# A change to a kernel

A Trainium2 kernel in raw Bass. Each change is traced through the code before it is run; then its result is given, and at the end why.

## The inputs

From the reference program:

~~~python
kernel_name = 'mk_perceiver_d2_seqx_r2_989c77'
~~~

The reference program's inputs, by name, type and shape:

~~~text
x: float32 [1, 512, 512]
ctx_1024: float32 [1, 8192, 512]
L0_xattn_W_Q: float32 [512, 512]
L0_xattn_b_Q: float32 [512]
L0_xattn_W_K: float32 [512, 512]
L0_xattn_b_K: float32 [512]
L0_xattn_W_V: float32 [512, 512]
L0_xattn_b_V: float32 [512]
L0_xattn_W_O: float32 [512, 512]
L0_xattn_b_O: float32 [512]
L0_attn_W_in: float32 [512, 512]
L0_attn_Kx: float32 [256, 1, 3]
L0_attn_Kz: float32 [256, 1, 3]
L0_attn_W_xproj: float32 [48, 256]
L0_attn_W_dt: float32 [256, 32]
L0_attn_b_dt: float32 [256]
L0_attn_A_log: float32 [256, 8]
L0_attn_D: float32 [256]
L0_attn_W_out: float32 [512, 512]
L0_ffn_wg: float32 [512, 8]
L0_ffn_W1: float32 [8, 512, 2048]
L0_ffn_b1: float32 [8, 2048]
L0_ffn_W2: float32 [8, 2048, 512]
L0_ffn_b2: float32 [8, 512]
L1_xattn_in_proj_weight: float32 [1536, 512]
L1_xattn_in_proj_bias: float32 [1536]
L1_xattn_out_w: float32 [512, 512]
L1_xattn_out_b: float32 [512]
L1_attn_Wq: float32 [512, 512]
L1_attn_Wk: float32 [512, 512]
L1_attn_Wv: float32 [512, 512]
L1_attn_Wb: float32 [512, 4]
L1_attn_conv_q: float32 [4, 512]
L1_attn_conv_k: float32 [4, 512]
L1_attn_conv_v: float32 [4, 512]
L1_attn_g_rms: float32 [128]
L1_attn_Wo: float32 [512, 512]
L1_attn_ln_g: float32 [512]
L1_attn_ln_b: float32 [512]
L1_ffn_router_w: float32 [8, 512]
L1_ffn_router_b: float32 [8]
L1_ffn_gate_w: float32 [8, 2048, 512]
L1_ffn_up_w: float32 [8, 2048, 512]
L1_ffn_down_w: float32 [8, 512, 2048]
~~~

## The kernel

This version passes the check below. Parts that the changes do not touch are left out, as marked.

~~~python
from contextlib import ExitStack, contextmanager
import concourse.bass as bass
from concourse import mybir
F32 = mybir.dt.float32
F32R = mybir.dt.float32r
I32 = mybir.dt.int32
U32 = mybir.dt.uint32
ALU = mybir.AluOpType
ACT = mybir.ActivationFunctionType
X = mybir.AxisListType.X
P = 128
TOK, D = 512, 512
TT, KD = TOK // P, D // P
KEYS = 8192
CHUNK = 512
NCHUNK = KEYS // CHUNK
KT = KEYS // P
HEADS, DH = 16, 32
EPS = 1e-5
INNER, DSTATE, DTRANK = 256, 8, 32
DHEADS = 4
CONV = 4
EXPERTS, FF = 8, 2048
CAPACITY = int(TOK / EXPERTS * 1.25) + 1
FT = FF // P
FB = FF // 512
LEVELS = 7
TILES1 = (2 * TOK + EXPERTS * (P - 1)) // P
class Mark:
    def __init__(self, lane, n):
        self.lane, self.n, self.terms = lane, n, list(lane.terms)
class Lane:
    def __init__(self, nc, ctx, name, unit=1):
        self.sem = ctx.enter_context(nc.semaphore(name))
        self.name, self.unit, self.n, self.terms = name, unit, 0, []
    def did(self, instruction):
        instruction.then_inc(self.sem, self.unit)
        self.n += self.unit
        return Mark(self, self.n)
    def now(self, open_steps=0):
        return Mark(self, self.n - open_steps * self.unit)
def wait(engine, *marks):
    for m in marks:
        value = m.n
        for register, per_turn in m.terms:
            value = register * per_turn + value
        engine.wait_ge(m.lane.sem, value)
class Core:
    def __init__(self, nc, ctx):
        self.nc, self.ctx = nc, ctx
        self.pe, self.act, self.dve, self.pool, self.sp = nc.tensor, nc.scalar, nc.vector, nc.gpsimd, nc.sync
        self.engines = [self.pe, self.act, self.dve, self.pool, self.sp]
        self.mm = Lane(nc, ctx, "pe_steps")
        self.ac = Lane(nc, ctx, "act_steps")
        self.ve = Lane(nc, ctx, "dve_steps")
        self.go = Lane(nc, ctx, "pool_steps")
        self.in_ = [Lane(nc, ctx, f"load_{k}", 16) for k in range(8)]
        self.q_in = [Lane(nc, ctx, f"load_q_{k}", 16) for k in range(2)]
        self.v_in = [Lane(nc, ctx, f"load_v_{k}", 16) for k in range(2)]
        self.out = [Lane(nc, ctx, f"store_{k}", 16) for k in range(8)]
        self.used = Lane(nc, ctx, "pieces_used")
        self.bias = Lane(nc, ctx, "load_biases", 16)
        self.lanes = [self.mm, self.ac, self.ve, self.go, self.used, self.bias, *self.q_in, *self.v_in, *self.in_, *self.out]
        self.const = {}
        for lane in self.lanes:
            self.sp.sem_inc(lane.sem, 64)
            lane.n = 64
        self.psum = ctx.enter_context(nc.psum_tensor("psum", [P, 8, 512], F32))
        self.bank = [self.psum[:, b, :] for b in range(8)]
    @contextmanager
    def loop(self, turns, steps):
        before = [lane.n for lane in self.lanes]
        with self.nc.Fori(0, turns) as turn:
            for lane, n in steps.items():
                lane.terms.append((turn, n * lane.unit))
            yield turn
            for lane in steps:
                lane.terms.pop()
        for lane, n in zip(self.lanes, before):
            made = steps.get(lane, 0) * lane.unit
            assert lane.n - n == made, (lane.name, (lane.n - n) // lane.unit, steps.get(lane, 0))
            lane.n = n + turns * made
    def barrier(self):
        for engine in self.engines:
            wait(engine, *[lane.now() for lane in self.lanes])
        self.nc.all_engine_barrier()
    def sb(self, stack, name, shape, dtype=F32):
        return stack.enter_context(self.nc.sbuf_tensor(name, shape, dtype))
def load(c, lane, to, source):
    return lane.did(c.sp.dma_start(to, source))
def project_context(c, A, S):
    with ExitStack() as st:
        wk = c.sb(st, "wk", [P, 2, KD, D])
        wv = c.sb(st, "wv", [P, 2, KD, D])
        bk = c.sb(st, "bk", [P, 2, KD])
        bv = c.sb(st, "bv", [P, 2, D])
        cx = c.sb(st, "cx", [P, 2, KD, CHUNK])
        kparts = c.sb(st, "kparts", [P, 4, 2, CHUNK], F32R)
        vrow = c.sb(st, "vrow", [P, 2, HEADS, CHUNK // P, DH])
        for l in range(2):
            load(c, c.in_[2], wk[:, l], A["wk"][l])
            load(c, c.in_[2], wv[:, l], A["wv"][l])
            load(c, c.in_[2], bk[:, l], A["bk"][l])
            load(c, c.in_[2], bv[:, l], A["bv"][l].partition_broadcast(P))
        weights = c.in_[2].now()
        wait(c.pe, weights)
        wait(c.act, weights)
        wait(c.dve, weights)
        unit = 0
        per_chunk = 2 * 4 + 2 * 4
        steps = {c.mm: 2 * per_chunk, c.ac: 2 * 8, c.ve: 2 * per_chunk, c.in_[0]: 1, c.in_[1]: 1,
                 **{c.out[s]: 2 * 2 * 2 for s in range(4)}, c.out[4]: 2, c.out[5]: 2}
        with c.loop(NCHUNK // 2, steps) as turn:
            for u in range(2):
                wait(c.sp, c.mm.now(per_chunk))
                load(c, c.in_[u], cx[:, u], A["ctx"][bass.ds((turn * 2 + u) * P, P), :].rearrange("p (k n) -> p k n", k=KD))
                wait(c.pe, c.in_[u].now())
                for l in range(2):
                    for b in range(KD):
                        bank = c.bank[unit % 8]
                        wait(c.pe, c.ve.now(7))
                        for k in range(KD):
                            last = c.pe.matmul(bank[:], wk[:, l, k, b * P:(b + 1) * P], cx[:, u, k, :], start=k == 0, stop=k == KD - 1)
                        made = c.mm.did(last)
                        slot = b
                        wait(c.act, made, c.out[slot].now())
                        high = c.ac.did(c.act.activation(kparts[:, slot, 0, :], bank[:], ACT.Identity, bias=bk[:, l, b:b + 1]))
                        wait(c.dve, high)
                        low = c.ve.did(c.dve.scalar_tensor_tensor(kparts[:, slot, 1, :], bank[:], bk[:, l, b:b + 1], kparts[:, slot, 0, :].bitcast(F32), ALU.add, ALU.subtract))
                        wait(c.sp, low)
                        for part in range(2):
                            c.out[slot].did(c.sp.dma_start(S["k"][l, part, b * P:(b + 1) * P, bass.ds((turn * 2 + u) * CHUNK, CHUNK)], kparts[:, slot, part, :].bitcast(F32)))
                        unit += 1
                    wait(c.dve, c.out[4 + l].now())
                    for t in range(CHUNK // P):
                        bank = c.bank[unit % 8]
                        wait(c.pe, c.ve.now(7))
                        for k in range(KD):
                            last = c.pe.matmul(bank[:], cx[:, u, k, t * P:(t + 1) * P], wv[:, l, k, :], start=k == 0, stop=k == KD - 1)
                        made = c.mm.did(last)
                        wait(c.dve, made)
                        c.ve.did(c.dve.tensor_tensor(vrow[:, l, :, t, :], bank[:].rearrange("p (h d) -> p h d", h=HEADS), bv[:, l, :].rearrange("p (h d) -> p h d", h=HEADS), ALU.add))
                        unit += 1
                    wait(c.sp, c.ve.now())
                    c.out[4 + l].did(c.sp.dma_start(
                        S["v"][l].rearrange("h p t d -> p h (t d)")[:, :, bass.ds((turn * 2 + u) * (CHUNK // P) * DH, CHUNK // P * DH)],
                        vrow[:, l].rearrange("p h t d -> p h (t d)")))
        c.barrier()
def normalize(c, st, x, name):
    xn = c.sb(st, name + "_rows", [P, TT, D])
    xt = c.sb(st, name + "_cols", [P, KD, TOK])
    stats = c.sb(st, name + "_stats", [P, TT, 6])
    mv = c.sb(st, name + "_mv", [P, TT, 2])
    std = c.sb(st, name + "_std", [P, TT, 2])
    for t in range(TT):
        m = c.ve.did(c.dve.bn_stats(stats[:, t, :], x[:, t, :]))
    wait(c.dve, m)
    for t in range(TT):
        m = c.ve.did(c.dve.bn_aggr(mv[:, t, :], stats[:, t, :]))
    wait(c.dve, m)
    m = c.ve.did(c.dve.tensor_scalar(std[:, :, 0], mv[:, :, 1], EPS, None, ALU.add))
    wait(c.act, m)
    m = c.ac.did(c.act.activation(std[:, :, 1], std[:, :, 0], ACT.Sqrt))
    wait(c.dve, m)
    m = c.ve.did(c.dve.reciprocal(std[:, :, 0], std[:, :, 1]))
    wait(c.dve, m)
    for t in range(TT):
        m = c.ve.did(c.dve.tensor_scalar(xn[:, t, :], x[:, t, :], mv[:, t, 0:1], std[:, t, 0:1], ALU.subtract, ALU.mult))
    wait(c.pe, m)
    to_columns(c, xt, xn)
    return xn, xt
def to_columns(c, xt, xn):
    for k in range(KD):
        for t in range(TT):
            last = c.pe.transpose(c.bank[k][:, t * P:(t + 1) * P], xn[:, t, k * P:(k + 1) * P], c.ident[:])
        m = c.mm.did(last)
        wait(c.act, m)
        c.ac.did(c.act.copy(xt[:, k, :], c.bank[k][:]))
def linear_t(c, bank, w, xt, b, kd=KD):
    for k in range(kd):
        last = c.pe.matmul(bank, w[:, k, b * P:(b + 1) * P], xt[:, k, :], start=k == 0, stop=k == kd - 1)
    return c.mm.did(last)
def add_rows(c, x, at, w, bias=None, kd=KD):
    for t in range(TT):
        for k in range(kd):
            last = c.pe.matmul(c.bank[t][:], at[:, k, t * P:(t + 1) * P], w[:, k, :], start=k == 0, stop=k == kd - 1)
        m = c.mm.did(last)
        wait(c.dve, m)
        m = c.ve.did(c.dve.tensor_tensor(x[:, t, :], c.bank[t][:], x[:, t, :], ALU.add))
        if bias is not None:
            wait(c.dve, m)
            c.ve.did(c.dve.tensor_tensor(x[:, t, :], x[:, t, :], bias, ALU.add))
def cross_attention(c, A, S, x, l):
    with ExitStack() as st:
        with ExitStack() as st2:
            wq = c.sb(st2, f"wq{l}", [P, KD, D])
            bq = c.sb(st2, f"bq{l}", [P, KD])
            qf = c.sb(st2, f"qf{l}", [P, KD, TOK])
            qparts = c.sb(st2, f"qparts{l}", [P, KD, 2, TOK], F32R)
            load(c, c.in_[0], wq[:], A["wq"][l])
            w_in = load(c, c.in_[0], bq[:], A["bq"][l])
            xn, xt = normalize(c, st2, x, f"ln_a{l}")
            wait(c.pe, c.ac.now(), w_in)
            wait(c.dve, w_in)
            for b in range(KD):
                m = linear_t(c, c.bank[b][:], wq, xt, b)
                wait(c.dve, m)
                m = c.ve.did(c.dve.tensor_scalar(qf[:, b, :], c.bank[b][:], bq[:, b:b + 1], DH ** -0.5, ALU.add, ALU.mult))
                wait(c.dve, m)
                m = c.ve.did(c.dve.tensor_copy(qparts[:, b, 0, :], qf[:, b, :]))
                wait(c.dve, m)
                m = c.ve.did(c.dve.tensor_tensor(qparts[:, b, 1, :], qf[:, b, :], qparts[:, b, 0, :].bitcast(F32), ALU.subtract))
                wait(c.sp, m)
                for part in range(2):
                    c.out[7].did(c.sp.dma_start(S["q"][l, part, b * P:(b + 1) * P, :], qparts[:, b, part, :].bitcast(F32)))
            c.barrier()
        KROWS = 3 * DH + 1
        QUADS, PARTS = KT // 4, 4
        PART = KEYS // PARTS
        ks = [c.sb(st, f"ks{l}_{s}", [KROWS, KEYS], F32R) for s in range(2)]
        qs = [c.sb(st, f"qs{l}_{s}", [KROWS, TOK], F32R) for s in range(2)]
        vs = [c.sb(st, f"vs{l}_{s}", [P, KT, DH]) for s in range(2)]
        pt = c.sb(st, f"pt{l}", [P, 8, TOK])
        run_max = c.sb(st, f"run_max{l}", [P, 2, TOK])
        col_max = c.sb(st, f"col_max{l}", [P, TT])
        partial = c.sb(st, f"partial{l}", [P, 2, TOK])
        total = c.sb(st, f"total{l}", [P, TT])
        rows = c.sb(st, f"head_rows{l}", [P, TT, D])
        wo = c.sb(st, f"wo{l}", [P, KD, D])
        bo = c.sb(st, f"bo{l}", [P, D])
        at = c.sb(st, f"heads{l}", [P, KD, TOK])
        P1_BANK, OUT_BANK, SUM_BANK = 3, 6, 7
        for s in range(2):
            c.ve.did(c.dve.tensor_copy(ks[s][3 * DH:KROWS, :], c.ones[3 * DH:KROWS, 0:1].to_broadcast([1, KEYS])))
        def load_k(h, s, part):
            for at, which in ((0, 0), (1, 1), (2, 0)):
                c.in_[4 * s + part].did(c.sp.dma_start(ks[s][at * DH:(at + 1) * DH, part * PART:(part + 1) * PART].bitcast(F32),
                                                       S["k"][l, which, bass.ds(h * DH, DH), part * PART:(part + 1) * PART]))
        def load_q(h, s):
            for at, which in ((0, 0), (1, 0), (2, 1)):
                c.q_in[s].did(c.sp.dma_start(qs[s][at * DH:(at + 1) * DH, :].bitcast(F32), S["q"][l, which, bass.ds(h * DH, DH), :]))
        def load_v(h, s):
            c.v_in[s].did(c.sp.dma_start(vs[s][:], S["v"][l].rearrange("h p t d -> (h p) (t d)")[bass.ds(h * P, P), :].rearrange("p (t d) -> p t d", d=DH)))
        def first_pass(s, t, read):
            bank = c.bank[P1_BANK + t % 3]
            if t % (KT // PARTS) == 0:
                wait(c.pe, c.in_[4 * s + t // (KT // PARTS)].now())
            wait(c.pe, read[-3])
            m = c.mm.did(c.pe.matmul(bank[:], ks[s][0:3 * DH, t * P:(t + 1) * P], qs[s][0:3 * DH, :], start=True, stop=True))
            wait(c.dve, m, read[-2])
            if t > 1:
                op = c.dve.tensor_tensor(run_max[:, t % 2, :], bank[:], run_max[:, t % 2, :], ALU.max)
            else:
                op = c.dve.tensor_copy(run_max[:, t % 2, :], bank[:])
            read.append(c.ve.did(op))
        def merge_maxima():
            wait(c.dve, c.ve.now())
            return c.ve.did(c.dve.tensor_tensor(run_max[:, 0, :], run_max[:, 0, :], run_max[:, 1, :], ALU.max))
        def shift_columns(merged):
            wait(c.pe, merged)
            for t in range(TT):
                last = c.pe.transpose(c.bank[P1_BANK][:, t * P:(t + 1) * P], run_max[:, 0, t * P:(t + 1) * P], c.ident[:])
            m = c.mm.did(last)
            wait(c.dve, m)
            return c.ve.did(c.dve.tensor_reduce(col_max[:], c.bank[P1_BANK][:].rearrange("p (t n) -> p t n", t=TT), X, ALU.max))
        def shift_row(s, columns):
            wait(c.pe, columns)
            for t in range(TT):
                last = c.pe.matmul(c.bank[P1_BANK + 1][3 * DH:KROWS, t * P:(t + 1) * P], col_max[:, t:t + 1], c.ident[:], start=True, stop=True)
            m = c.mm.did(last)
            wait(c.dve, m)
            return c.ve.did(c.dve.tensor_scalar(qs[s][3 * DH:KROWS, :], c.bank[P1_BANK + 1][3 * DH:KROWS, :], -1.0, None, ALU.mult))
        def second_pass(s, t, exps):
            wait(c.pe, exps[-3])
            bank = c.bank[(t + s) % 3]
            m = c.mm.did(c.pe.matmul(bank[:], ks[s][:, t * P:(t + 1) * P], qs[s][:], start=True, stop=True))
            wait(c.act, m)
            exps.append(c.ac.did(c.act.activation(pt[:, t % 8, :], bank[:], ACT.Exp)))
        def weigh(s, quad, exp_done, is_v):
            wait(c.pe, exp_done)
            bank = c.bank[OUT_BANK if is_v else SUM_BANK]
            for j in range(4):
                t = 4 * quad + j
                lhs = vs[s][:, t, :] if is_v else c.ones[:, 0:DH]
                last = c.pe.matmul(bank[j * DH:(j + 1) * DH, :], lhs, pt[:, t % 8, :], start=quad == 0, stop=quad == QUADS - 1)
            return c.mm.did(last)
        def weigh_last(s, exp_done):
            weigh(s, QUADS - 1, exp_done, True)
            return weigh(s, QUADS - 1, exp_done, False)
        def take_partials(weighed):
            wait(c.dve, weighed)
            c.ve.did(c.dve.tensor_copy(partial[:, 0, :], c.bank[OUT_BANK][:]))
            return c.ve.did(c.dve.tensor_copy(partial[:, 1, :], c.bank[SUM_BANK][:]))
        def finish_head(h, taken):
            wait(c.pe, taken)
            out, sums = c.bank[P1_BANK][:, 0:TT * DH], c.bank[P1_BANK][:, TT * DH:TT * DH + TT]
            for t in range(TT):
                c.pe.matmul(out[:, t * DH:(t + 1) * DH], partial[:, 0, t * P:(t + 1) * P], c.fold[:], start=True, stop=True)
                last = c.pe.matmul(sums[:, t:t + 1], partial[:, 1, t * P:(t + 1) * P], c.fold[:, 0:1], start=True, stop=True)
            m = c.mm.did(last)
            wait(c.dve, m)
            m = c.ve.did(c.dve.reciprocal(total[:], sums))
            wait(c.dve, m)
            return c.ve.did(c.dve.tensor_tensor(rows[:, :, bass.ds(h * DH, DH)], out.rearrange("p (t d) -> p t d", t=TT),
                                                total[:, :, None].to_broadcast([P, TT, DH]), ALU.mult))
        def head(h, s, has_previous=True, has_next=True, loads=True):
            n = 1 - s
            exps = [c.ac.now(1), c.ac.now(), c.ac.now()]
            last_exp = exps[-1]
            read, columns = [], None
            tiles = list(range(KT)) if has_next else []
            wait(c.pe, c.ve.now(), c.v_in[s].now())
            def next_tiles(count):
                for _ in range(min(count, len(tiles))):
                    first_pass(n, tiles.pop(0), read)
            for quad in range(QUADS):
                weighs = exps[-1]
                second_pass(s, 4 * quad, exps)
                if quad == 0:
                    for t in range(1, 4):
                        second_pass(s, t, exps)
                    if has_previous:
                        taken = take_partials(weigh_last(n, last_exp))
                    if has_next:
                        wait(c.sp, c.mm.now())
                        load_v(h + 1, n)
                    continue
# ... lines 328 to 337 left out
                if loads and (quad + 1) % (QUADS // PARTS) == 0:
                    wait(c.sp, c.mm.now())
                    load_k(h + 2, s, quad // (QUADS // PARTS))
                    if quad == QUADS - 1:
                        load_q(h + 2, s)
                if quad == 1:
                    if has_previous:
                        wait(c.pe, taken)
                    weigh(s, 0, weighs, True)
                    weigh(s, 0, weighs, False)
                    read += 3 * [finish_head(h - 1, taken) if has_previous else c.ve.now()]
                    if has_next:
# ... lines 350 to 353 left out
                if quad == QUADS - 1 and has_next:
                    shift_row(n, columns)
                weigh(s, quad - 1, weighs, False)
                if quad == QUADS - 2 and has_next:
                    columns = shift_columns(merged)
# ... lines 359 to 362 left out
        for s in range(2):
            for part in range(PARTS):
                load_k(s, s, part)
            load_q(s, s)
        load_v(0, 0)
        load(c, c.bias, wo[:], A["wo"][l])
        load(c, c.bias, bo[:], A["bo"][l].partition_broadcast(P))
        read = 3 * [c.ve.now()]
        wait(c.pe, c.q_in[0].now(), c.ve.now())
        for t in range(KT):
            first_pass(0, t, read)
        shift_row(0, shift_columns(merge_maxima()))
        head(0, 0, has_previous=False)
        steps = {c.mm: 2 * (KT + KT + 2 * QUADS + 1 + 2), c.ac: 2 * KT, c.ve: 2 * (2 + 2 + KT + 2 + 1),
                 c.v_in[0]: 1, c.v_in[1]: 1, c.q_in[0]: 3, c.q_in[1]: 3, **{lane: 3 for lane in c.in_}}
        PEELED = 4
        with c.loop((HEADS - PEELED) // 2, steps) as turn:
            for u in range(2):
                head(turn * 2 + 1 + u, 1 - u)
        head(HEADS - 3, 1)
        head(HEADS - 2, 0, loads=False)
        head(HEADS - 1, 1, has_next=False, loads=False)
        finish_head(HEADS - 1, take_partials(weigh_last(1, c.ac.now())))
        wait(c.pe, c.ve.now(), c.bias.now())
        wait(c.dve, c.bias.now())
        to_columns(c, at, rows)
        wait(c.pe, c.ac.now())
        add_rows(c, x, at, wo, bo[:])
        c.barrier()
def silu_conv(c, out, padded, taps, ntap, scratch):
    m = c.ve.did(c.dve.tensor_scalar(scratch, padded[:, 0:TOK], taps[:, 0:1], None, ALU.mult))
    for j in range(1, ntap):
        wait(c.dve, m)
        m = c.ve.did(c.dve.scalar_tensor_tensor(scratch, padded[:, j:j + TOK], taps[:, j:j + 1], scratch, ALU.mult, ALU.add))
    wait(c.act, m)
    return c.ac.did(c.act.activation(out, scratch, ACT.Silu))
def softplus(c, out, v, tmp):
    m = c.ve.did(c.dve.tensor_scalar(tmp, v, -1.0, None, ALU.mult))
    wait(c.dve, m)
    m = c.ve.did(c.dve.tensor_tensor(tmp, v, tmp, ALU.max))
    wait(c.act, m)
    m = c.ac.did(c.act.activation(tmp, tmp, ACT.Exp, scale=-1.0))
    wait(c.act, m)
    m = c.ac.did(c.act.activation(tmp, tmp, ACT.Ln, bias=1.0))
    wait(c.dve, m)
    return c.ve.did(c.dve.scalar_tensor_tensor(out, v, 0.0, tmp, ALU.max, ALU.add))
def selective_scan(c, A, x):
    CB = INNER // P
    with ExitStack() as st:
# ... lines 412 to 429 left out
        for to, name in ((w_in, "w_in"), (w_out, "w_out"), (w_x, "w_xproj"), (w_dt, "w_dt"), (chan, "chan")):
            m = load(c, c.in_[0], to[:], A[name])
        ready = m
        wait(c.dve, ready)
# ... lines 434 to 436 left out
        _, xt = normalize(c, st, x, "ln_s")
# ... lines 438 to 447 left out
        for bank, lo, n in ((4, 0, DTRANK), (5, DTRANK, DSTATE), (6, DTRANK + DSTATE, DSTATE)):
# ... lines 449 to 451 left out
        wait(c.act, m)
        m = c.ac.did(c.act.copy(dt_raw[:], c.bank[4][0:DTRANK, :]))
        c.ac.did(c.act.activation(bc[:, 0, :], c.bank[5][0:DSTATE, :], ACT.Tanh))
        c.ac.did(c.act.activation(bc[:, 1, :], c.bank[6][0:DSTATE, :], ACT.Tanh))
# ... lines 456 to 468 left out
        for s in range(DSTATE):
            for which, to in ((0, bterm), (1, cterm)):
# ... lines 471 to 473 left out
                wait(c.act, m)
                c.ac.did(c.act.copy(to[:, s, :], bank[:]))
        wait(c.act, c.ve.now())
        wait(c.dve, c.ac.now())
# ... lines 478 to 502 left out
def route(c, st, A, xt, l, wr, br):
# ... lines 504 to 527 left out
    wait(c.dve, m)
    return logits, best, hot
def ranks(c, st, l, chosen):
    rank = c.sb(st, f"rank{l}", [P, TT, EXPERTS])
# ... lines 532 to 537 left out
        last = c.pe.matmul(c.bank[6][:, 0:EXPERTS], c.ones[:], chosen[:, s, :], start=s == 0, stop=s == TT - 1)
# ... lines 539 to 542 left out
    wait(c.dve, m)
    return rank, count
def expert_tiles(c, st, A, x, xn, pos, gate, l, tiles, expert_of):
    n = f"moe{l}_"
# ... lines 547 to 566 left out
    mm_turn = 2 + FB + (0 if two else 0) + 1
    steps = {c.ve: ve_turn, c.ac: ac_turn, c.mm: mm_turn, used: pieces}
    for r in range(ring):
        steps[c.in_[r]] = pieces // ring
    if not two:
        steps[c.bias] = 2
    with c.loop(tiles, steps) as turn:
        expert = expert_of(turn)
        if not two:
            wait(c.sp, c.ac.now(), c.ve.now())
            load(c, c.bias, bias1[:], A[n + "b1"][bass.ds(expert * P, P), :])
            load(c, c.bias, bias2[:], A[n + "b2"][bass.ds(expert * P, P), :])
            biases = c.bias.now()
        arrived = []
        for w in range(pieces):
            slot = w % ring
            wait(c.sp, used.now(ring - 1 - w))
            arrived.append(load(c, c.in_[slot], piece[:, slot], A[n + "w"][bass.ds((expert * pieces + w) * P, P), :].rearrange("p (k n) -> p k n", k=KD)))
        wait(c.dve, c.mm.now(), c.ve.now())
        m = c.ve.did(c.dve.tensor_scalar(slots[:], slots[:], float(P), None, ALU.add))
# ... lines 587 to 597 left out
        for t in range(TT):
            last = c.pe.transpose(c.bank[4][:, t * P:(t + 1) * P], selw[:, t, :], c.ident[:])
        made = c.mm.did(last)
        for k in range(KD):
            for t in range(TT):
                last = c.pe.matmul(c.bank[5][:, k * P:(k + 1) * P], xn[:, t, k * P:(k + 1) * P], sel[:, t, :], start=t == 0, stop=t == TT - 1)
        gathered = c.mm.did(last)
        wait(c.act, gathered)
        m = c.ac.did(c.act.copy(xg[:], c.bank[5][:].rearrange("p (k n) -> p k n", k=KD)))
        wait(c.act, made)
        c.ac.did(c.act.copy(selwt[:], c.bank[4][:]))
        wait(c.pe, m)
        def hidden(fb):
            outs = []
            for which in range(2 if two else 1):
                w = fb * 2 + which if two else fb
                bank = c.bank[2 * (fb % 2) + which]
                wait(c.pe, arrived[w])
                for k in range(KD):
                    last = c.pe.matmul(bank[:], xg[:, k, :], piece[:, w % ring, k, :], start=k == 0, stop=k == KD - 1)
                outs.append(used.did(last))
            wait(c.act, outs[0])
            part = h[:, fb * 512:(fb + 1) * 512]
            if not two:
                return c.ac.did(c.act.copy(part, c.bank[2 * (fb % 2)][:]))
            m = c.ac.did(c.act.activation(part, c.bank[2 * (fb % 2)][:], ACT.Silu))
            wait(c.dve, m, outs[1])
            return c.ve.did(c.dve.tensor_tensor(part, part, c.bank[2 * (fb % 2) + 1][:], ALU.mult))
        def turn_hidden(fb, made):
            wait(c.pe, made)
            bank = c.bank[6 + fb % 2]
            wait(c.pe, c.ac.now(1) if two else c.ac.now(FT // FB + 1))
# ... lines 630 to 633 left out
            if two:
                return c.ac.did(c.act.copy(ht[:, fb * 4:(fb + 1) * 4, :], bank[:].rearrange("p (j n) -> p j n", j=4)))
            if fb == 0:
                wait(c.act, biases)
            for j in range(FT // FB):
                f = fb * (FT // FB) + j
                m = c.ac.did(c.act.activation(ht[:, f, :], bank[:, j * P:(j + 1) * P], ACT.Gelu, bias=bias1[:, f:f + 1]))
            return m
        before = None
        for fb in range(FB):
            if fb >= 2:
                wait(c.pe, c.ve.now(1) if two else c.ac.now(0))
            made = hidden(fb)
            if fb:
                turned = turn_hidden(fb - 1, before)
            before = made
        turned = turn_hidden(FB - 1, before)
        wait(c.pe, turned)
        for db in range(FB):
            w = pieces - FB + db
            wait(c.pe, arrived[w])
            for j in range(4):
                f = db * 4 + j
# ... lines 657 to 673 left out
def experts_top1(c, A, x):
    with ExitStack() as st:
# ... lines 676 to 678 left out
        prod = c.sb(st, "prod0", [P, TT, EXPERTS])
        ready = load(c, c.in_[0], wr[:], A["moe0_router"])
        c.ve.did(c.dve.memset(br[:], 0.0))
        xn, xt = normalize(c, st, x, "ln_m0")
        wait(c.pe, ready, c.ac.now())
        logits, best, hot = route(c, st, A, xt, 0, wr, br[:])
        rank, _ = ranks(c, st, 0, hot[:, :, 0, :])
        for t in range(TT):
            m = c.ve.did(c.dve.tensor_scalar(prod[:, t, :], logits[:, t, :], best[:, t, 0:1], None, ALU.subtract))
        wait(c.act, m)
        m = c.ac.did(c.act.activation(prod[:], prod[:], ACT.Exp))
        wait(c.dve, m)
        total, weight, r, e, valid, slot = (small[:, k, :] for k in range(6))
        m = c.ve.did(c.dve.tensor_reduce(total, prod[:], X, ALU.add))
        wait(c.dve, m)
# ... lines 694 to 702 left out
        wait(c.dve, c.ve.now())
        m = c.ve.did(c.dve.scalar_tensor_tensor(slot, e, float(P), r, ALU.mult, ALU.add))
        wait(c.dve, m)
        m = c.ve.did(c.dve.tensor_tensor(slot, slot, valid, ALU.mult))
        wait(c.dve, m)
        m = c.ve.did(c.dve.tensor_scalar(slot, slot, -1.0, None, ALU.add))
        wait(c.dve, m)
        expert_tiles(c, st, A, x, xn, [slot], [weight], 0, EXPERTS, lambda turn: turn)
def experts_top2(c, A, x):
    with ExitStack() as st:
# ... lines 713 to 720 left out
        owneri = c.sb(st, "owneri", [1, TILES1], I32)
        load(c, c.in_[0], wr[:], A["moe1_router"])
        for t in range(TT):
            ready = load(c, c.in_[0], br[:, t, :], A["moe1_router_b"].partition_broadcast(P))
        xn, xt = normalize(c, st, x, "ln_m1")
        wait(c.pe, ready, c.ac.now())
# ... lines 727 to 730 left out
        d, w1, w2, slot1, slot2 = (small[:, k, :] for k in range(5))
        m = c.ve.did(c.dve.tensor_tensor(d, best[:, :, 1], best[:, :, 0], ALU.subtract))
        wait(c.act, m)
        m = c.ac.did(c.act.activation(d, d, ACT.Exp))
# ... lines 735 to 739 left out
        c.ve.did(c.dve.tensor_tensor(w2, d, w1, ALU.mult))
        need, end, start, part = (tile_of[:, k, :] for k in range(4))
        m = c.ve.did(c.dve.tensor_scalar(need, count[:], 0.0, None, ALU.is_gt))
        for k in range(1, TT):
# ... lines 744 to 747 left out
        wait(c.dve, m)
        m = c.ve.did(c.dve.tensor_tensor(start, end, need, ALU.subtract))
        wait(c.dve, m)
        m = c.ve.did(c.dve.tensor_scalar(start, start, float(P), -1.0, ALU.mult, ALU.add))
        wait(c.dve, m)
        m = c.ve.did(c.dve.tensor_tensor(chosen[:], rank[:], start[:, None, :].to_broadcast([P, TT, EXPERTS]), ALU.add))
        wait(c.dve, m)
        for j, slot in ((0, slot1), (1, slot2)):
            m = c.ve.did(c.dve.tensor_tensor(prod[:], hot[:, :, j, :], chosen[:], ALU.mult))
            wait(c.dve, m)
            m = c.ve.did(c.dve.tensor_reduce(slot, prod[:], X, ALU.add))
            wait(c.dve, m)
        m = c.ve.did(c.dve.tensor_tensor(owner[:], end[0:1, None, :].to_broadcast([1, TILES1, EXPERTS]),
# ... lines 761 to 766 left out
        m = c.ve.did(c.dve.tensor_copy(owneri[:], ownerf[:]))
        wait(c.sp, m)
        expert_tiles(c, st, A, x, xn, [slot1, slot2], [w1, w2], 1, TILES1,
                     lambda turn: c.sp.value_load(owneri[0:1, bass.ds(turn, 1)], min_val=0, max_val=EXPERTS - 1))
def delta_rule(c, A, x):
    with ExitStack() as st:
# ... lines 773 to 781 left out
        for to, n in zip(w, "qkvo"):
            load(c, c.in_[0], to[:], A["d_w" + n])
        load(c, c.in_[0], wb[:], A["d_wb"])
        load(c, c.in_[0], taps[:], A["d_taps"])
        load(c, c.in_[0], g_rms[:], A["d_rms"])
        load(c, c.in_[0], ln[:, 0, :], A["d_lng"].partition_broadcast(P))
        ready = load(c, c.in_[0], ln[:, 1, :], A["d_lnb"].partition_broadcast(P))
        c.ve.did(c.dve.memset(padded[:, :, 0:CONV - 1], 0.0))
        xn, xt = normalize(c, st, x, "ln_d")
# ... lines 791 to 825 left out
        per = lambda n: c.sb(st, n, [P, TT, DHEADS, P])
        below, below_t, inv, inv_t, qk, vrow, krow = (per("d_" + n) for n in ("below", "below_t", "inv", "inv_t", "qk", "vrow", "krow"))
        lev = c.sb(st, "d_lev", [P, 2, DHEADS, P])
        prod = c.sb(st, "d_prod", [P, 2, DHEADS, P])
        flat = lambda a: a.rearrange("p h n -> p (h n)")
        over_heads = lambda mask: mask[:, None, :].to_broadcast([P, DHEADS, P])
        heads_of = lambda bank: bank[:].rearrange("p (h n) -> p h n", h=DHEADS)
        def four(bank, lhs, rhs):
            for h in range(DHEADS):
                last = c.pe.matmul(bank[:, h * P:(h + 1) * P], lhs(h), rhs(h), start=True, stop=True)
            return c.mm.did(last)
        def four_transposes(bank, of):
            for h in range(DHEADS):
                last = c.pe.transpose(bank[:, h * P:(h + 1) * P], of(h), c.ident[:])
            return c.mm.did(last)
        for t in range(TT):
            at = slice(t * P, (t + 1) * P)
# ... lines 843 to 851 left out
            wait(c.act, m2)
            c.ac.did(c.act.copy(flat(vrow[:, t]), c.bank[2][:]))
            m2 = four_transposes(c.bank[3], lambda h: k[:, h, at])
            wait(c.act, m2)
            c.ac.did(c.act.copy(flat(krow[:, t]), c.bank[3][:]))
            wait(c.pe, m)
            m2 = four_transposes(c.bank[4], lambda h: below[:, t, h, :])
# ... lines 859 to 863 left out
            wait(c.dve, c.ve.now())
            c.ve.did(c.dve.tensor_tensor(inv[:, t], over_heads(c.ident), inv[:, t], ALU.subtract))
            c.ve.did(c.dve.tensor_tensor(inv_t[:, t], over_heads(c.ident), inv_t[:, t], ALU.subtract))
        for level in range(1, LEVELS):
            for t in range(TT):
# ... lines 869 to 873 left out
                wait(c.act, m)
                m = c.ac.did(c.act.copy(flat(prod[:, r]), c.bank[4 * r][:]))
                wait(c.pe, m)
                m = four(c.bank[4 * r + 1], lambda h: inv_t[:, t, h, :], lambda h: prod[:, r, h, :])
                m2 = four(c.bank[4 * r + 2], lambda h: prod[:, r, h, :], lambda h: inv_t[:, t, h, :])
                wait(c.dve, m2)
                c.ve.did(c.dve.tensor_tensor(inv[:, t], inv[:, t], heads_of(c.bank[4 * r + 1]), ALU.subtract))
                c.ve.did(c.dve.tensor_tensor(inv_t[:, t], inv_t[:, t], heads_of(c.bank[4 * r + 2]), ALU.subtract))
        c.barrier()
        S = c.sb(st, "d_state", [P, DHEADS, P])
# ... lines 884 to 890 left out
        for t in range(TT):
# ... lines 892 to 894 left out
            wait(c.dve, m)
            m = c.ve.did(c.dve.tensor_tensor(rhs[:], vrow[:, t], heads_of(c.bank[0]), ALU.subtract))
            wait(c.dve, m)
            m = c.ve.did(c.dve.tensor_tensor(rhs[:], rhs[:], beta[:, t, :, None].to_broadcast([P, DHEADS, P]), ALU.mult))
# ... lines 899 to 903 left out
            for h in range(DHEADS):
                c.pe.matmul(c.bank[2][:, h * P:(h + 1) * P], q[:, h, at], S[:, h, :], start=True, stop=False)
                last = c.pe.matmul(c.bank[2][:, h * P:(h + 1) * P], qk[:, t, h, :], u[:, h, :], start=False, stop=True)
            mo = c.mm.did(last)
            ms = four(c.bank[3], lambda h: krow[:, t, h, :], lambda h: u[:, h, :])
# ... lines 909 to 924 left out
        for h in range(DHEADS):
# ... lines 926 to 928 left out
            wait(c.act, m)
            c.ac.did(c.act.activation(xt[:, h, :], c.bank[4 + h][:], ACT.Identity, scale=g_rms[:, 0:1]))
        wait(c.pe, c.ac.now())
        add_rows(c, xn, xt, w[3])
# ... lines 933 to 948 left out
        for t in range(TT):
            c.ve.did(c.dve.tensor_scalar(xn[:, t, :], xn[:, t, :], mv[:, t, 0:1], std[:, t, 0:1], ALU.subtract, ALU.mult))
        for which, op in ((0, ALU.mult), (1, ALU.add)):
            wait(c.dve, c.ve.now())
# ... lines 953 to 956 left out
def perceiver(nc, A, out, stages=range(1, 8)):
    with ExitStack() as ctx:
        c = Core(nc, ctx)
        scratch = {
            "k": nc.dram_tensor("k_parts", [2, 2, D, KEYS], F32, kind="Internal").ap(),
            "v": nc.dram_tensor("v_heads", [2, HEADS, P, KT, DH], F32, kind="Internal").ap(),
            "q": nc.dram_tensor("q_parts", [2, 2, D, TOK], F32, kind="Internal").ap(),
            "heads": nc.dram_tensor("head_outputs", [D, TOK], F32, kind="Internal").ap(),
        }
        x = c.sb(ctx, "x_rows", [P, TT, D])
        const = c.sb(ctx, "constants", [P, CONST_COLS])
        for name, (lo, hi) in CONST_AT.items():
            c.const[name] = const[:, lo:hi]
        c.ident, c.ones, c.iota, c.upto, c.lower, c.level0, c.fold, c.pick = (
            c.const[n] for n in ("ident", "ones", "iota", "upto", "lower", "level0", "fold", "pick"))
        c.level_t = [c.const["level_t"][:, k * P:(k + 1) * P] for k in range(LEVELS)]
        load(c, c.in_[0], const[:], A["constants"])
        load(c, c.in_[0], x[:], A["x"].rearrange("(t p) d -> p t d", p=P))
        c.barrier()
        if 1 in stages:
# ... lines 977 to 991 left out
CONST_AT, CONST_COLS = {}, 0
# ... lines 993 to 996 left out
def constants(np):
    i, j = np.arange(P)[:, None], np.arange(P)[None, :]
    level = [(i // (2 << n) == j // (2 << n)) & ((i >> n) % 2 == 1) & ((j >> n) % 2 == 0) for n in range(LEVELS)]
    parts = {
        "ident": i == j, "ones": i + j >= 0, "iota": j + 0 * i, "upto": i <= j, "lower": i > j, "level0": level[0],
        "level_t": np.concatenate([m.T for m in level], 1),
        "fold": i % DH == j[:, :DH],
        "pick": np.concatenate([(i == s) & (j >= 0) for s in range(DSTATE)], 1),
    }
    return np.concatenate([parts[n].astype(np.float32) for n in CONST_AT], 1)
def arrange(np, x, ctx_1024, **w):
    def rows(a, k=None):
        return a.reshape(-1, P, a.shape[-1]).transpose(1, 0, 2)
    def column(a):
        return a.reshape(-1, P).T
    ipw, ipb = w["L1_xattn_in_proj_weight"], w["L1_xattn_in_proj_bias"]
    g, u, dn = w["L1_ffn_gate_w"], w["L1_ffn_up_w"], w["L1_ffn_down_w"]
    def in_pieces(a):
        return a.reshape(EXPERTS, KD, P, FB, 512).transpose(0, 3, 2, 1, 4).reshape(EXPERTS, FB, P, KD * 512)
    def out_pieces(a):
        return a.reshape(EXPERTS, FB, 4, P, D).transpose(0, 1, 3, 2, 4).reshape(EXPERTS, FB, P, 4 * D)
    gu = np.stack([in_pieces(g.transpose(0, 2, 1)), in_pieces(u.transpose(0, 2, 1))], 2).reshape(EXPERTS, 2 * FB, P, KD * 512)
    A = {
        "constants": constants(np),
        "x": x.reshape(TOK, D),
        "ctx": ctx_1024.reshape(NCHUNK, CHUNK, KD, P).transpose(0, 3, 2, 1).reshape(NCHUNK * P, KD * CHUNK),
        "wq": np.stack([rows(w["L0_xattn_W_Q"]), rows(ipw[0:D].T)]),
        "wk": np.stack([rows(w["L0_xattn_W_K"]), rows(ipw[D:2 * D].T)]),
        "wv": np.stack([rows(w["L0_xattn_W_V"]), rows(ipw[2 * D:].T)]),
        "wo": np.stack([rows(w["L0_xattn_W_O"]), rows(w["L1_xattn_out_w"].T)]),
        "bq": np.stack([column(w["L0_xattn_b_Q"]), column(ipb[0:D])]),
        "bk": np.stack([column(w["L0_xattn_b_K"]), column(ipb[D:2 * D])]),
        "bv": np.stack([w["L0_xattn_b_V"], ipb[2 * D:]]),
        "bo": np.stack([w["L0_xattn_b_O"], w["L1_xattn_out_b"]]),
        "w_in": rows(w["L0_attn_W_in"].T),
# ... lines 1032 to 1051 left out
    }
    return {name: np.ascontiguousarray(a) for name, a in A.items()}
def kernel(**inputs):
    import numpy as np
    import concourse.bacc as bacc
    from concourse.bass_utils import run_bass_kernel_spmd
    arrays = arrange(np, **{k: np.asarray(v) for k, v in inputs.items()})
    nc = bacc.Bacc("TRN2", target_bir_lowering=False, num_devices=1)
    aps = {name: nc.dram_tensor("in_" + name, a.shape, mybir.dt.from_np(a.dtype), kind="ExternalInput").ap() for name, a in arrays.items()}
    out = nc.dram_tensor("out", (TOK, D), F32, kind="ExternalOutput").ap()
    perceiver(nc, aps, out)
    result = run_bass_kernel_spmd(nc, [{"in_" + name: a for name, a in arrays.items()}], core_ids=[0])
    return result.results[0]["out"].reshape(1, TOK, D)
~~~

## The check

Each version is built for the chip and then run in the instruction-level simulator with its race detector on. The run must end, and the outputs must be finite and agree with the reference within bounds. A version can fail by a data race, a semaphore race, a deadlock, NaN or inf, wrong values, a read of memory that it has not written, or a refusal by the build. The simulator fills memory that was never written with NaN and refuses most reads of bytes that still belong to an earlier tile.

## Change 1, to the kernel above

~~~diff
--- before.py
+++ after.py
@@ -88,58 +88,73 @@
         return stack.enter_context(self.nc.sbuf_tensor(name, shape, dtype))
 def load(c, lane, to, source):
     return lane.did(c.sp.dma_start(to, source))
+def split(c, high, low, source):
+    m = c.ac.did(c.act.copy(high, source))
+    wait(c.dve, m)
+    return c.ve.did(c.dve.tensor_tensor(low, source, high.bitcast(F32), ALU.subtract))
+def product(c, out, lhs, rhs, start, stop):
+    c.pe.matmul(out, lhs[0], rhs[0], start=start, stop=False)
+    c.pe.matmul(out, lhs[0], rhs[1], start=False, stop=False)
+    return c.pe.matmul(out, lhs[1], rhs[0], start=False, stop=stop)
 def project_context(c, A, S):
     with ExitStack() as st:
-        wk = c.sb(st, "wk", [P, 2, KD, D])
-        wv = c.sb(st, "wv", [P, 2, KD, D])
+        raw = c.sb(st, "w_raw", [P, 2, KD, D])
+        w = {n: [c.sb(st, f"w{n}_{part}", [P, 2, KD, D], F32R) for part in ("high", "low")] for n in "kv"}
         bk = c.sb(st, "bk", [P, 2, KD])
         bv = c.sb(st, "bv", [P, 2, D])
-        cx = c.sb(st, "cx", [P, 2, KD, CHUNK])
+        cx = c.sb(st, "cx", [P, KD, CHUNK])
+        cparts = c.sb(st, "cparts", [P, 2, 2, KD, CHUNK], F32R)
         kparts = c.sb(st, "kparts", [P, 4, 2, CHUNK], F32R)
         vrow = c.sb(st, "vrow", [P, 2, HEADS, CHUNK // P, DH])
         for l in range(2):
-            load(c, c.in_[2], wk[:, l], A["wk"][l])
-            load(c, c.in_[2], wv[:, l], A["wv"][l])
             load(c, c.in_[2], bk[:, l], A["bk"][l])
             load(c, c.in_[2], bv[:, l], A["bv"][l].partition_broadcast(P))
-        weights = c.in_[2].now()
-        wait(c.pe, weights)
-        wait(c.act, weights)
-        wait(c.dve, weights)
+        for n, slot in (("k", 0), ("k", 1), ("v", 0), ("v", 1)):
+            wait(c.sp, c.ve.now(1))
+            m = load(c, c.in_[slot], raw[:, slot], A["w" + n][slot])
+            wait(c.act, m)
+            wait(c.dve, m)
+            split(c, w[n][0][:, slot], w[n][1][:, slot], raw[:, slot])
+        wait(c.pe, c.ve.now())
+        wait(c.act, c.in_[2].now())
+        wait(c.dve, c.in_[2].now())
         unit = 0
         per_chunk = 2 * 4 + 2 * 4
-        steps = {c.mm: 2 * per_chunk, c.ac: 2 * 8, c.ve: 2 * per_chunk, c.in_[0]: 1, c.in_[1]: 1,
+        steps = {c.mm: 2 * per_chunk, c.ac: 2 * 9, c.ve: 2 * per_chunk, c.go: 2, c.in_[4]: 1, c.in_[5]: 1,
                  **{c.out[s]: 2 * 2 * 2 for s in range(4)}, c.out[4]: 2, c.out[5]: 2}
         with c.loop(NCHUNK // 2, steps) as turn:
             for u in range(2):
-                wait(c.sp, c.mm.now(per_chunk))
-                load(c, c.in_[u], cx[:, u], A["ctx"][bass.ds((turn * 2 + u) * P, P), :].rearrange("p (k n) -> p k n", k=KD))
-                wait(c.pe, c.in_[u].now())
+                wait(c.sp, c.go.now())
+                arrived = load(c, c.in_[4 + u], cx[:], A["ctx"][bass.ds((turn * 2 + u) * P, P), :].rearrange("p (k n) -> p k n", k=KD))
+                wait(c.act, arrived, c.mm.now(per_chunk))
+                m = c.ac.did(c.act.copy(cparts[:, u, 0], cx[:]))
+                wait(c.pool, m)
+                m = c.go.did(c.pool.tensor_tensor(cparts[:, u, 1], cx[:], cparts[:, u, 0].bitcast(F32), ALU.subtract))
+                wait(c.pe, m)
                 for l in range(2):
                     for b in range(KD):
                         bank = c.bank[unit % 8]
                         wait(c.pe, c.ve.now(7))
                         for k in range(KD):
-                            last = c.pe.matmul(bank[:], wk[:, l, k, b * P:(b + 1) * P], cx[:, u, k, :], start=k == 0, stop=k == KD - 1)
+                            last = product(c, bank, [x[:, l, k, b * P:(b + 1) * P] for x in w["k"]], [cparts[:, u, x, k, :] for x in range(2)], k == 0, k == KD - 1)
                         made = c.mm.did(last)
-                        slot = b
-                        wait(c.act, made, c.out[slot].now())
-                        high = c.ac.did(c.act.activation(kparts[:, slot, 0, :], bank[:], ACT.Identity, bias=bk[:, l, b:b + 1]))
+                        wait(c.act, made, c.out[b].now())
+                        high = c.ac.did(c.act.activation(kparts[:, b, 0, :], bank, ACT.Identity, bias=bk[:, l, b:b + 1]))
                         wait(c.dve, high)
-                        low = c.ve.did(c.dve.scalar_tensor_tensor(kparts[:, slot, 1, :], bank[:], bk[:, l, b:b + 1], kparts[:, slot, 0, :].bitcast(F32), ALU.add, ALU.subtract))
-                        wait(c.sp, low)
+                        low = c.ve.did(c.dve.scalar_tensor_tensor(kparts[:, b, 1, :], bank, bk[:, l, b:b + 1], kparts[:, b, 0, :].bitcast(F32), ALU.add, ALU.subtract))
+                        wait(c.act, low)
                         for part in range(2):
-                            c.out[slot].did(c.sp.dma_start(S["k"][l, part, b * P:(b + 1) * P, bass.ds((turn * 2 + u) * CHUNK, CHUNK)], kparts[:, slot, part, :].bitcast(F32)))
+                            c.out[b].did(c.act.dma_start(S["k"][l, part, b * P:(b + 1) * P, bass.ds((turn * 2 + u) * CHUNK, CHUNK)], kparts[:, b, part, :].bitcast(F32)))
                         unit += 1
                     wait(c.dve, c.out[4 + l].now())
                     for t in range(CHUNK // P):
                         bank = c.bank[unit % 8]
                         wait(c.pe, c.ve.now(7))
                         for k in range(KD):
-                            last = c.pe.matmul(bank[:], cx[:, u, k, t * P:(t + 1) * P], wv[:, l, k, :], start=k == 0, stop=k == KD - 1)
+                            last = product(c, bank, [cparts[:, u, x, k, t * P:(t + 1) * P] for x in range(2)], [x[:, l, k, :] for x in w["v"]], k == 0, k == KD - 1)
                         made = c.mm.did(last)
                         wait(c.dve, made)
-                        c.ve.did(c.dve.tensor_tensor(vrow[:, l, :, t, :], bank[:].rearrange("p (h d) -> p h d", h=HEADS), bv[:, l, :].rearrange("p (h d) -> p h d", h=HEADS), ALU.add))
+                        c.ve.did(c.dve.tensor_tensor(vrow[:, l, :, t, :], bank.rearrange("p (h d) -> p h d", h=HEADS), bv[:, l, :].rearrange("p (h d) -> p h d", h=HEADS), ALU.add))
                         unit += 1
                     wait(c.sp, c.ve.now())
                     c.out[4 + l].did(c.sp.dma_start(
~~~

### Trace

1. Hunks in order, no judgement.
 - New helpers `split` (ACT copy, then DVE subtract; one `ac`, one `ve`) and `product` (three matmuls into one output).
 - Allocations: `wk`, `wv` become `raw` and four F32R weight tensors; `cx` becomes single; `cparts` [P,2,2,KD,CHUNK] F32R is new.
 - Prologue: biases stay on `in_[2]`; weights go through `raw[:, slot]` on `in_[0]`/`in_[1]`, four splits.
 - `steps`: `ac` 2*9, `go` 2, `in_[4]` and `in_[5]` 1 each, replacing `in_[0]` and `in_[1]`.
 - Loop head: SP waits on `go`, loads `cx`; ACT copies, Pool subtracts, PE waits on Pool.
 - K part: `product` replaces the F32 matmul; the `kparts` stores move from SP to ACT.
 - V part: `product`; `bank[:]` becomes `bank`.

2. Space per partition. `raw` 2·4·512·4 = 16384; four weight tensors 65536; `bk` 32; `bv` 4096; `cx` 8192; `cparts` 32768; `kparts` 16384; `vrow` 16384: total 159776. `x_rows` adds 8192. The printed parts of `constants` give 6·128 + 7·128 + 32 + 8·128 = 2720 columns, 10880 bytes. The total is 178848, against about 212992 usable. It fits by over 30 KiB.

3. Prologue reuse of `raw`. Let `ve` be 64 at entry. Trip (k,0): SP waits 63, loads `raw[:,0]`; split gives `ac` 65, `ve` 65. Trip (k,1): SP waits 64, loads `raw[:,1]`; `ve` 66. Trip (v,0) overwrites `raw[:,0]`: SP waits `c.ve.now(1)` = 65, the DVE read of (k,0). The ACT read of (k,0) came earlier, since DVE did `wait(c.dve, m)` on it. Trip (v,1): waits 66, which is the split of (k,1). Every overwrite is covered. The lane `in_[0]` has one DMA in flight at a time: its first was awaited by ACT and DVE before `ve` 65. All waits are for full sums, which is what the Trainium skill's DMA page requires for landed data.

4. Who writes the weights before PE reads them? `split(c, w[n][0][:, slot], w[n][1][:, slot], raw[:, slot])` writes high and low for both slots and both names. `wait(c.pe, c.ve.now())` is 68, the last DVE step, and DVE waited for each ACT copy. All four tensors are complete. ACT and DVE wait for `in_[2]` = 64 + 4·16 = 128 before touching `bk` and `bv`.

5. Loop counts. Per u: `ac` 1 + 2·4 = 9, `ve` 16, `mm` 16, `go` 1. Each `out[b]` gets 2 stores per l, 4 per u, 8 per turn, as `2 * 2 * 2`. `out[4]`, `out[5]` get 2 each; `in_[4]`, `in_[5]` one each. The assertion in `loop` holds. `go` ends at 64 + 16 = 80, and `barrier` waits for it.

6. `cx` is now a single buffer. Can the load of chunk i overwrite what chunk i−1 still reads? `wait(c.sp, c.go.now())` is 64 + i, reached after the Pool op of chunk i−1; Pool started after the ACT copy (`wait(c.pool, m)`), so both readers are done. For i = 0 the value is 64, already there; for i = 1, 65; for i = 15, 79. Pool's own read of `cx` follows ACT's wait on `arrived` through `ac`. The single buffer costs overlap, not order.

7. `cparts[:, u]` is reused two chunks later. ACT waits `c.mm.now(per_chunk)`: at chunk i this is 64 + 16i − 16. Chunk 0: 48. Chunk 2: 80, meaning all units of chunks 0 completed. Chunk 15: 288, chunks 0 to 14 complete. The last reader is chunk i−2, so ACT's write of the high half is safe, and Pool's low half follows it. Pool's old read of the high half preceded the PE work it released. PE waits for Pool, which implies both halves are written.

8. PSUM banks. `wait(c.pe, c.ve.now(7))` with base 68: unit 8 waits 68 + 8 − 7 = 69, the DVE step of unit 0, and for K units that step follows the ACT read by `wait(c.dve, high)`. A turn has 32 units, so `unit % 8` repeats across turns; in turn 1, unit 0 waits 68 + 32 − 7 = 93, the step of unit 24, which used bank 0. The changed base shifts both sides equally, so engines never meet in one bank.

9. Accumulation in `product`. For k = 0 the first matmul has start=True, the following eleven have start=False, and only the last at k = 3 has stop=True. Each group owns its whole bank, so the first clears the right bits. Completion is marked on the last matmul; the skill's TensorE page says matmuls complete in program order, so one increment suffices.

10. Indices and values. K: lhs `w["k"]` parts `[:, l, k, b*P:(b+1)*P]`, rhs `cparts[:, u, x, k, :]`; V has the roles swapped with `w["v"]` at [P,512]. The pairs are high·high, high·low, low·high. The omitted low·low is second order in the rounding error, the same style of split already used for `kparts` and `qparts`. The comprehension variable `x` hides nothing, as `project_context` has no outer `x`.

11. Operand legality. Both matmul operands are F32R, outputs F32 in one bank of 512. ACT writing F32R was already done for `kparts`, DVE likewise for `qparts`. The new one is Pool: `c.pool.tensor_tensor(cparts[:, u, 1], cx[:], ...)` with all three operands in SBUF, so the PSUM ban does not bite, and shapes are all [P,4,512]. The Trainium skill does not say whether a Pool output may be F32R; its text gives ordinary Pool arithmetic as fp32. This remains open as a small risk.

12. Stores moved to ACT. ACT does `wait(c.act, low)` before `c.act.dma_start`; `low` follows `high`, so both halves of `kparts[:, b]` are written. The skill allows DMA from the ACT queue. Reuse: ACT waits `c.out[b].now()`, the full sum of both stores, before writing again; DVE's write follows ACT's. SP lost only its `low` wait, needed only by those stores; the V store keeps `wait(c.sp, c.ve.now())`, unchanged `out[4 + l]` waits guard `vrow`.

13. Is there a cycle? In one chunk ACT waits on PE and its earlier K stores, then DVE; DVE waits on ACT, on PE in the V units, and on earlier V stores; PE waits on older DVE steps and Pool. SP issues the V stores of chunk i, then the load of chunk i+1, whose `go` is already produced by chunk i's head. ACT reaches the head of chunk i+1 after its last K store and needs only the load and `mm` of chunk i−1. Nothing depends on its own future.

14. Downstream, lane bases for `go`, `ve`, `ac` and `in_` differ, but printed users take `now()` or relative steps. `head` and `perceiver` are partly left out; nothing printed uses an absolute count. The barrier separates the DRAM stores from later reads.

15. No fault follows from the printed lines. The riskiest new access is the reload of single `cx`, closed by `wait(c.sp, c.go.now())`. What remains is the Pool F32R output and slightly larger rounding ahead of the routers. The forecast is a pass.

Verdict before the run: it passes the check (chance of passing: 86 in 100).

### Result

The version passed the check.

## Why change 1 passed

A near version failed with a semaphore race:

~~~text
SemaphoreRace: Activation (I-240) waits for semaphore $104 load_0 >= 128, which can be met by SP (I-237) (incremented it to 128) and also by SP (I-281) (incremented it to 144): on hardware the wait may pass after either.
~~~

From that version to this one:

~~~diff
--- before.py
+++ after.py
@@ -121,10 +121,10 @@
         unit = 0
         per_chunk = 2 * 4 + 2 * 4
-        steps = {c.mm: 2 * per_chunk, c.ac: 2 * 9, c.ve: 2 * per_chunk, c.go: 2, c.in_[0]: 1, c.in_[1]: 1,
+        steps = {c.mm: 2 * per_chunk, c.ac: 2 * 9, c.ve: 2 * per_chunk, c.go: 2, c.in_[4]: 1, c.in_[5]: 1,
                  **{c.out[s]: 2 * 2 * 2 for s in range(4)}, c.out[4]: 2, c.out[5]: 2}
         with c.loop(NCHUNK // 2, steps) as turn:
             for u in range(2):
                 wait(c.sp, c.go.now())
-                arrived = load(c, c.in_[u], cx[:], A["ctx"][bass.ds((turn * 2 + u) * P, P), :].rearrange("p (k n) -> p k n", k=KD))
+                arrived = load(c, c.in_[4 + u], cx[:], A["ctx"][bass.ds((turn * 2 + u) * P, P), :].rearrange("p (k n) -> p k n", k=KD))
                 wait(c.act, arrived, c.mm.now(per_chunk))
                 m = c.ac.did(c.act.copy(cparts[:, u, 0], cx[:]))
~~~

The riskiest line is the first `cx` load. On the first trip `wait(c.sp, c.go.now())` asks for 64, which is already there, so SP may issue that load while ACT still waits for the (v,0) load. SP orders this load behind no ACT or DVE step of the final splits.

The near version issued it on `c.in_[u]`. `load_0` starts at 64, is 96 after the constants and `x`, 112 after (k,0), 128 after (v,0) and 144 after the first `cx` load. The message names that pair: Activation I-240 waits for 128, which SP I-237 or SP I-281 can meet. `load_1` did not share the fault by the printed code: its first `cx` load comes after SP's wait for `go` 65, which follows ACT's (v,1) copy, and after SP's `wait(c.sp, c.ve.now())` for the V stores of chunk 0, which follows DVE's (v,1) step.

Here `c.in_[4 + u]` puts the load on lanes with no pending wait. Their later reuse is ordered: chunk 2 loads only after `go` reaches 66, and Pool took that step after ACT's wait on `load_4`. Within the prologue, `wait(c.sp, c.ve.now(1))` holds (v,0) back until ACT and DVE have passed their waits for (k,0).

The rule that a wait must not be one that a further increment, not ordered behind it, can also meet comes from the message. The Trainium skill's DMA page gives the hardware ground: two DMAs in flight on one semaphore can fill each other's count.

The trace in hindsight. The forecast was right. The trace did not reach the real risk. Step 3 showed one `raw` load in flight per lane, and step 6 saw that the first `go` wait is already met, but neither asked which waits were pending when the `cx` load starts, nor why the lanes became `in_[4]` and `in_[5]`. Step 7 is false: "Chunk 15: 288, chunks 0 to 14 complete". 288 − 64 = 224 = 14 · 16, so chunks 0 to 13 are complete; that still covers the last reader, chunk 13. The result settles step 11's doubt for the build and simulator: Pool may write `cparts` as F32R. It also settles step 15's rounding doubt within the check's bounds. The entry value `ve` 64 in steps 3 and 8 rests on partly left-out `perceiver`.

To carry over. When a change adds loads before a loop, check whether the loop's first load shares their semaphore and can be issued before every engine has passed its wait on the earlier value, especially where the loop's guard is already met on the first trip.
